# A change to a kernel

A Trainium2 kernel in Tile. Each change is traced through the code before it is run; then its result is given, and at the end why.

## The inputs

The reference program's inputs, by name, type and shape:

~~~text
x: float32 [8192, 32]
src: int32 [262144]
dst: int32 [262144]
edge_attr_32: float32 [262144, 32]
edge_attr_4: float32 [262144, 4]
edge_type_64: int32 [262144]
edge_weight: float32 [262144]
L0_gnn_weight: float32 [64, 32, 32]
L3_gnn_W1: float32 [32, 64]
L3_gnn_b1: float32 [64]
L3_gnn_W2: float32 [64, 256]
L3_gnn_b2: float32 [256]
L3_gnn_si_w0: float32 [8, 8]
L3_gnn_si_w1: float32 [8, 8]
~~~

## The kernel

This version passes the check below. Parts that the changes do not touch are left out, as marked.

~~~python
from contextlib import ExitStack
import numpy as np
import concourse.bacc as bacc
import concourse.bass as bass
import concourse.tile as tile
from concourse import mybir
from concourse._compat import with_exitstack
from concourse.bass_utils import run_bass_kernel_spmd
from concourse.masks import make_identity
FP = mybir.dt.float32
BF = mybir.dt.bfloat16
I32 = mybir.dt.int32
AF = mybir.ActivationFunctionType
OP = mybir.AluOpType
AX = mybir.AxisListType
PSUM = bass.MemoryType.PSUM
DRAM = bass.MemoryType.DRAM
P = 128
N = 8192
E = 262144
D = 32
R = 64
NB = N // P
EPS = 1e-5
ALPHA = 0.25
C110 = 1.0 / np.sqrt(3.0)
SI = 1.0 / np.sqrt(8.0)
TT = E // P
GT = 8
GG = TT // GT
WS = N // GG
WT = 32
LC = 8
NC = E // P
TG = 4
GE = TG * P
NPAD = NB * GE
NSLOT = E + NPAD
NG = NSLOT // GE
SG = 8
NSG = NG // SG
ST = SG * TG
NT = NSLOT // P
W = 40
BC = 16
CH = 64
CC = 512
NCC = P * D // CC
class Flow:
    def __init__(self, tc, engine, name):
        self.e, self.n, self.seen = engine, 0, {}
        self.sem = tc.alloc_semaphore(f"{name}_done")
    def after(self, *marks):
        for sem, n in filter(None, marks):
            if self.seen.get(id(sem), 0) < n:
                self.e.wait_ge(sem, n)
                self.seen[id(sem)] = n
        return self.e
    def mark(self, ins):
        ins.then_inc(self.sem, 1)
        self.n += 1
        self.seen_self = self.n
        return (self.sem, self.n)
class Landing:
    def __init__(self, tc, name):
        self.sem, self.n = tc.alloc_semaphore(name), 0
    def add(self, ins):
        ins.then_inc(self.sem, 16)
        self.n += 16
        return (self.sem, self.n)
    def mark(self):
        return (self.sem, self.n)
MS = 64
RG = 4
NU = N // 8
CB = 256
AW = 41200
U8 = mybir.dt.uint8
@with_exitstack
def in_order(ctx: ExitStack, tc, x, a, w0, w1, b1, w2, si, keep):
    nc = tc.nc
    dram = ctx.enter_context(tc.tile_pool(name="fdram", bufs=1, space=DRAM))
    const = ctx.enter_context(tc.tile_pool(name="fconst", bufs=1))
    pool = ctx.enter_context(tc.tile_pool(name="fps", bufs=1, space=PSUM))
    m = {}
    m["ytab"] = dram.tile([N * R, D], FP, name="fytab")
    m["xtab"] = dram.tile([N, D], FP, name="fxtab")
    m["hist"] = dram.tile([GG + 4, 8, 16], FP, name="fhist")
    m["amat"] = dram.tile([P, NU * 512], FP, name="famat")
    m["cmat"] = dram.tile([P, NU * 512], U8, name="fcmat")
    def sb(name, shape, dt=FP):
        m[name] = const.tile(shape, dt, name="f_" + name)
    sb("x_b", [P, NB, D])
    for name, dt in (("src", I32), ("row", I32), ("rel", FP)):
        sb(name, [P, TT], dt)
    sb("ident", [P, P])
    sb("shift", [P, 10 * WS])
    sb("iota_s", [P, P])
    sb("iota_b", [P, 16], BF)
    sb("stack", [P, D])
    sb("upper", [P, P])
    sb("small", [P, 8])
    sb("lnf", [P, 3, LC * D])
    sb("lns", [P, 4, LC])
    sb("arena", [P, AW])
    m["bank"] = pool.tile([P, 8, 512], FP, name="bank")
    res = keep.tile([P, NB, D], FP, name="x_a")
    m["x_a"] = res
    bad = keep.tile([1, 1], I32, name="bad")
    with tc.tile_critical():
        raw_layers(tc, x, a, w0, w1, b1, w2, si, m, bad)
    return res, bad
def raw_layers(tc, x, a, w0, w1, b1, w2, si, m, bad):
    nc = tc.nc
    PE, V, A, G, S = (Flow(tc, e, n) for e, n in ((nc.tensor, "pe"), (nc.vector, "dve"), (nc.scalar, "act"),
                                                  (nc.gpsimd, "pool"), (nc.sync, "sp")))
    bank, arena = m["bank"], m["arena"]
    x_a, x_b, src, row, rel = (m[k] for k in ("x_a", "x_b", "src", "row", "rel"))
    ident, shift, stack, small = (m[k] for k in ("ident", "shift", "stack", "small"))
    iota_s = m["iota_s"]
    ytab, xtab, hist, amat, cmat = (m[k] for k in ("ytab", "xtab", "hist", "amat", "cmat"))
    class Carve:
        def __init__(self, at=0):
            self.at = at
        def __call__(self, *shape, dt=FP, parts=P):
            n = int(np.prod(shape))
            words = n // {BF: 2, U8: 4}.get(dt, 1)
            v = arena[:parts, self.at:self.at + words]
            if dt != FP:
                v = v.bitcast(dt)
            self.at += words
            assert self.at <= AW, self.at
            if len(shape) == 2:
                v = v.rearrange("p (a b) -> p a b", b=shape[1])
            elif len(shape) == 3:
                v = v.rearrange("p (a b c) -> p a b c", b=shape[1], c=shape[2])
            elif len(shape) == 4:
                v = v.rearrange("p (a b c d) -> p a b c d", b=shape[1], c=shape[2], d=shape[3])
            return v
    def load(q, sem, dest, source):
        return Landing(tc, sem).add(q.e.dma_start(dest, source))
    def now(f):
        return (f.sem, f.n)
    def own(f, ins):
        mk = f.mark(ins)
        f.after(mk)
        return mk
    cut = Carve()
    meta_l = cut(P, 32, dt=BF)
    meta_k = cut(P, 32, dt=BF)
    meta_w = cut(P, 32)
    oh_l = cut(2, 16, P)
    oh_k = cut(2, 16, 2, 64)
    st_a = cut(2, 4, 2, 256)
    st_c = cut(2, 4, 2, 256, dt=U8)
    cut(1024)
    xg = cut(4, WT, D)
    oh = cut(4, GT, P, dt=BF)
    xp = cut(4, GT, 3, D, dt=BF)
    xr = cut(2, GT * D)
    win = cut(GG, D)
    end0 = cut.at
    cut = Carve(8192)
    rg = cut(64, MS, 3)
    rgi = rg.rearrange("p a b c -> p (a b c)").bitcast(I32).rearrange("p (a b c) -> p a b c", b=MS, c=3)
    cut = Carve(8192)
    nxt = cut(TT, dt=I32)
    base = cut(GG, GT, dt=I32)
    cut = Carve()
    oh_lo = cut(16 * GT, 16, 16, dt=BF)
    oh_hi = [cut(8 * GT, 16, 8, dt=BF)]
    dg = cut
    dg4, pre, idx, idx2 = dg(4, 64), dg(2, 64), dg(64, dt=I32), dg(64, dt=I32)
    NY = 5
    ys = cut(NY, 4, 512)
    w0_s = cut(R * D)
    xT = cut(NB // 4, P)
    oh_hi.append(cut(8 * GT, 16, 8, dt=BF))
    mask = cut(16, 16)
    c16 = cut(16, 16)
# ... lines 181 to 183 left out
    digits = x_b.rearrange("p d f -> p (d f)")
    hi_b = digits[:, 0:TT // 2].bitcast(BF)
    lo_b = digits[:, TT // 2:TT].bitcast(BF)
    iota = bank[:, 7, 0:P]
    w_ps = bank[:, 7, P:2 * P]
    x_ps = bank[:, 7, 2 * P:2 * P + GT * D]
    dsti = rel.bitcast(I32)
    x_in = load(A, "ld_xt", xT.rearrange("p j n -> p (j n)"), a["xT"])
    w_ld = Landing(tc, "ld_w0")
# ... lines 193 to 200 left out
    zm = V.mark(V.e.memset(z, 0.0))
    g2 = G.mark(G.e.iota(base, pattern=[[WS, GG], [0, GT]], base=-WS, channel_multiplier=0))
    g0 = G.mark(G.e.iota(iota_s, pattern=[[1, P]], base=0, channel_multiplier=0,
                         allow_small_or_imprecise_dtypes=True))
    own(G, G.e.memset(ident, 0.0))
    g1 = G.mark(G.e.affine_select(out=ident, in_=ident, compare_op=OP.not_equal, fill=1.0, base=0,
# ... lines 207 to 212 left out
    own(G, G.e.affine_select(out=mask, in_=mask, compare_op=OP.is_ge, fill=0.0, base=0,
                             pattern=[[0, 16], [-8, 16]], channel_multiplier=1))
    g4 = G.mark(G.e.affine_select(out=mask, in_=mask, compare_op=OP.is_ge, fill=0.0, base=7,
                                  pattern=[[0, 16], [8, 16]], channel_multiplier=-1))
    nm = G.mark(G.e.iota(node, pattern=[[1, 64]], base=0, channel_multiplier=64,
                         allow_small_or_imprecise_dtypes=True))
    eps, ok = small[:, 0:1], small[:, 2:6]
    V.e.memset(eps, EPS)
    V.e.memset(small[:, 1:2], 1.0)
    V.after(g0)
    V.e.tensor_copy(m["iota_b"], iota_s[:, 0:16])
    V.e.tensor_copy(iota, iota_s)
    V.after(g1, z0)
    V.e.tensor_copy(ids, ident)
    for q in range(4):
# ... lines 228 to 230 left out
    def beginnings():
        bf, xi = base.rearrange("p g t -> p (g t)"), x_a.rearrange("p d f -> p (d f)").bitcast(I32)
        V.after(dst_in, g2)
        own(V, V.e.tensor_tensor(bf, dsti, bf, op=OP.subtract))
        own(V, V.e.tensor_scalar(xi, bf, 15, None, op0=OP.bitwise_and))
        own(V, V.e.tensor_copy(lo_b.rearrange("p (n t g) -> p n t g", t=GT, g=16),
                               xi.rearrange("p (n g t) -> p n t g", t=GT, g=16)))
        own(V, V.e.tensor_scalar(xi, bf, 4, None, op0=OP.arith_shift_right))
        V.e.tensor_copy(hi_b.rearrange("p (n t g) -> p n t g", t=GT, g=16),
                        xi.rearrange("p (n g t) -> p n t g", t=GT, g=16))
        V.after(nxt_in)
        own(V, V.e.tensor_tensor(nxt, dsti, nxt, op=OP.is_gt))
        V.e.tensor_reduce(ok[:, 2:3], nxt, AX.X, OP.max)
        own(V, V.e.tensor_copy(rel, bf))
        for c in range(16):
            V.e.tensor_scalar(oh_lo[:, :, c, :], lo_b.rearrange("p (k g) -> p k g", g=16), float(c), None, op0=OP.is_equal)
        for h in range(2):
            n = 1024
            begun[h] = V.mark(V.e.tensor_tensor(oh_hi[h].rearrange("p k g c -> p (k g) c"),
                                                m["iota_b"][:, None, 0:8].to_broadcast([P, n, 8]),
                                                hi_b[:, n * h:n * (h + 1), None].to_broadcast([P, n, 8]), op=OP.is_equal))
        S.after(zm)
        h_ld = Landing(tc, "st_hist")
# ... lines 254 to 260 left out
        for k in range(8):
            PE.after(begun[k // 4], cm)
            for h in range(2):
                n = 2 * k + h
                for t in range(GT):
                    ins = PE.e.matmul(counts[:, h], oh_hi[n // 8][:, n % 8 * GT + t].rearrange("p g c -> p (g c)"),
                                      oh_lo[:, n * GT + t].rearrange("p c g -> p (c g)"),
# ... lines 268 to 293 left out
        vm = own(V, V.e.tensor_sub(pre[:, 1 - f, :], pre[:, f, :], deg))
# ... lines 295 to 327 left out
    def indirect(dest, table, ix):
        return G.e.indirect_dma_start(out=dest, out_offset=None, in_=table,
                                      in_offset=bass.IndirectOffsetOnAxis(ap=ix, axis=0))
# ... lines 331 to 336 left out
    for j in range(NB // 4):
        for c in range(4):
# ... lines 339 to 342 left out
            for h in range(2):
# ... lines 344 to 350 left out
                Q = A if busy or h == 0 else V
# ... lines 352 to 360 left out
    TP = 8
    g_ld = [[Landing(tc, f"gath{k}_{n}") for n in range(WT // TP)] for k in range(4)]
    LAG = 2
# ... lines 364 to 384 left out
    def normalize(l, c, acc, pm, x_in, x_out, x3=None):
# ... lines 386 to 391 left out
        vm = V.mark(V.e.tensor_sub(yc, y, lns[:, 1, :, None].to_broadcast([P, LC, D])))
        A.after(vm)
        V.after(A.mark(A.e.activation(sq, yc, AF.Square)))
        A.after(V.mark(V.e.tensor_reduce(lns[:, 2], sq, AX.X, OP.add)))
# ... lines 396 to 407 left out
        if l == 2:
            S.after(ln_last[0])
            x_st.add(S.e.dma_start(xtab.rearrange("(d p) f -> p d f", p=P)[:, ds, :], xo))
        return read
    def windows(c, acc, free):
        d0 = c * LC
# ... lines 414 to 424 left out
        for n, (j, lo, hi) in enumerate(todo):
            g0 = 4 * (d0 + lo) + j
            ins = PE.e.matmul(acc[:, lo * D:hi * D].rearrange("p (d f) -> p d f", f=D),
                              shift[:, P - WS * j:2 * P - WS * j], wv[:, g0 // 4:g0 // 4 + hi - lo, g0 % 4, :],
                              start=(n == 0), stop=(n == len(todo) - 1))
        return PE.mark(ins)
    def ready(c):
        return min(GG, 4 * (LC * (c + 1) - 1) + 5)
    def one_hot(o, t, n):
        return V.e.tensor_tensor(o, iota[:, None, :].to_broadcast([P, n, P]),
                                 rel[:, t:t + n, None].to_broadcast([P, n, P]), op=OP.is_equal)
    def slots():
        V.after(nm, begun["rec"])
        keyi, key = rgi[:, :, :, 1], rg[:, :, :, 1]
        srci, srcf = rgi[:, :, :, 0], rg[:, :, :, 0]
        hold = Carve(4096)(64, MS)
        holdi = hold.rearrange("p a b -> p (a b)").bitcast(I32).rearrange("p (a b) -> p a b", b=MS)
        own(V, V.e.tensor_copy(key, keyi))
        V.e.tensor_scalar(holdi, srci, 7, None, op0=OP.arith_shift_right)
        own(V, V.e.tensor_tensor(key, key, node[:, :, None].to_broadcast([P, 64, MS]), op=OP.subtract))
        own(V, V.e.tensor_scalar(key, key, 0.0, 1000.0, op0=OP.not_equal, op1=OP.mult))
        own(V, V.e.tensor_scalar(srci, srci, 127, None, op0=OP.bitwise_and))
        V.e.tensor_copy(srcf, srci)
        own(V, V.e.tensor_copy(hold, holdi))
        vm = V.mark(V.e.tensor_tensor(key, key, hold, op=OP.add))
        PE.after(vm)
        free = [None] * 4
        n = 0
        for f, dest in ((0, meta_l), (1, meta_k), (2, meta_w)):
            for k4 in range(8):
                b = n % 4
                n += 1
                PE.after(free[b])
                for k in range(4):
                    kp = 4 * k4 + k
                    ins = PE.e.transpose(bank[:, 3 + b, k * P:(k + 1) * P],
                                         rg[:, 2 * kp:2 * kp + 2, :, f].rearrange("p h s -> p (h s)"), ident)
                pm = PE.mark(ins)
                A.after(pm)
                free[b] = A.mark(A.e.activation(dest[:, :, 4 * k4:4 * k4 + 4].rearrange("p n k -> p k n"),
                                                bank[:, 3 + b, :].rearrange("p (k n) -> p k n", n=P), AF.Copy))
        return now(A)
    acc_free = [None]
    oh_used = [None, None]
# ... lines 469 to 471 left out
    units = [0]
    def matrices(i):
        b, pp, k0 = i % 2, i // 2, 16 * (i % 2)
        WB = 8
        if i % WB == 0:
            n = min(WB * 16, CB * 16 - i * 16)
            V.after(now(V))
            own(V, V.e.tensor_copy(w_ps[:, 0:n], meta_w.rearrange("p n k -> p (n k)")[:, i * 16:i * 16 + n]))
        V.after(oh_used[b])
        own(V, V.e.tensor_tensor(oh_k[:, b, :, 0, :], iota[:, None, 0:64].to_broadcast([P, 16, 64]),
                                 meta_k[:, pp, k0:k0 + 16, None].to_broadcast([P, 16, 64]), op=OP.is_equal))
        V.e.tensor_tensor(oh_l[:, b], iota[:, None, :].to_broadcast([P, 16, P]),
                          meta_l[:, pp, k0:k0 + 16, None].to_broadcast([P, 16, P]), op=OP.is_equal)
        wo = (i % WB) * 16
        vm = V.mark(V.e.tensor_tensor(oh_k[:, b, :, 1, :], oh_k[:, b, :, 0, :],
                                      w_ps[:, wo:wo + 16, None].to_broadcast([P, 16, 64]), op=OP.mult))
        PE.after(vm)
        for q in range(4):
            bk = [2 + (2 * units[0] + h) % 5 for h in range(2)]
            PE.after(*(bank_free[b5] for b5 in bk))
            for j in range(4):
                for h in range(2):
                    hs_ = slice(64 * h, 64 * h + 64)
                    ins = PE.e.matmul(bank[:, bk[h], P * j:P * (j + 1)],
                                      oh_l[hs_, b, 4 * q + j, :], oh_k[hs_, b, 4 * q + j].rearrange("p c s -> p (c s)"),
                                      start=True, stop=True)
            pm = PE.mark(ins)
            A.after(pm, st_ld[b].mark() if q == 0 and st_ld[b].n else None)
            for h in range(2):
                sjc = bank[:, bk[h], :].rearrange("p (j c s) -> p c s j", c=2, s=64)
                A.e.activation(st_c[:, b, q, h].rearrange("p (s j) -> p s j", j=4), sjc[:, 0], AF.Copy)
                bank_free[bk[h]] = am = A.mark(A.e.activation(st_a[:, b, q, h].rearrange("p (s j) -> p s j", j=4), sjc[:, 1], AF.Copy))
            units[0] += 1
        oh_used[b] = pm
        S.after(am)
        st_ld[b].add(S.e.dma_start(amat[:, 2048 * i:2048 * (i + 1)], st_a[:, b].rearrange("p u h c -> p (u h c)")))
        st_ld[b].add(S.e.dma_start(cmat[:, 2048 * i:2048 * (i + 1)], st_c[:, b].rearrange("p u h c -> p (u h c)")))
    NS = TT // WT
    NO = 4
    oh_free = [None] * NO
    agg_free = [freed[0], freed[0]]
    G.after(r0, *y_done)
    V.after(*y_done)
    PE.after(*freed)
    FIRST = 8
    made = 0
    done = 0
    per = 4
    AHEAD = 12
    landed = {}
    sums_of = {}
    made_at = [None]
    upper16 = -65536
    def fetch_rows(g, h, let):
        if g < GG:
            G.after(let)
            gathers(ytab, row, g * GT // WT, g * GT % WT + h * GT // 2, GT // 2)
            if h == 1:
                landed[g] = under_way[-1]
    def parts(g):
        k, t0, u = g * GT // WT % 4, g * GT % WT, g % 4
        xv = xg[:, k, t0:t0 + GT, :].rearrange("p t f -> p (t f)")
        r = xr[:, g % 2]
        pi = x_ps.bitcast(I32)
        part = [xp[:, u, :, c, :] for c in range(3)]
        tf = lambda v: v.rearrange("p (t f) -> p t f", f=D)
        V.after(landed[g], prev_parts[0])
        own(V, V.e.tensor_scalar(pi, xv.bitcast(I32), upper16, None, op0=OP.bitwise_and))
        V.e.tensor_copy(part[0], tf(x_ps))
        taken[k][g % 4] = own(V, V.e.tensor_tensor(r, xv, x_ps, op=OP.subtract))
        own(V, V.e.tensor_scalar(pi, r.bitcast(I32), upper16, None, op0=OP.bitwise_and))
        V.e.tensor_copy(part[1], tf(x_ps))
        prev_parts[0] = V.mark(V.e.tensor_tensor(part[2], tf(r), tf(x_ps), op=OP.subtract))
        return prev_parts[0]
    def bank_out(n):
        V.after(sums_of[per * n + per - 1])
        agg_free[n % 2] = vm = V.mark(V.e.tensor_reduce(
            win[:, per * n:per * (n + 1), :], bank[:, n % 2, 0:per * 3 * D].rearrange("p (g c f) -> p g f c", c=3, f=D),
            AX.X, OP.add))
        return vm
    prev_parts = [None]
    for g in range(AHEAD):
        for h in range(2):
            fetch_rows(g, h, None)
    for g in range(GG + 2):
        if g >= 2 and (g - 2) % per == per - 1:
            vm = bank_out((g - 2) // per)
            while done < NB // LC and ready(done) <= g - 1:
                acc = bank[:, (g - 2) // per % 2, 0:LC * D]
                agg_free[(g - 2) // per % 2] = vm = normalize(0, done, acc, windows(done, acc, (vm,)), x_a, x_b)
                done += 1
        if g >= GG:
            continue
        h, bk, c = g % NO, (g // per) % 2, g % per
        if g == FIRST // 2:
            V.after(slots(), x_in)
        V.after(oh_free[h])
        one_hot(oh[:, h], g * GT, GT)
        PE.after(parts(g))
        if c == 0:
            PE.after(agg_free[bk])
        for t in range(GT):
            ins = PE.e.matmul(bank[:, bk, 3 * c * D:3 * (c + 1) * D], oh[:, h, t, :],
                              xp[:, g % 4, t].rearrange("p c f -> p (c f)"), start=(t == 0), stop=(t == GT - 1))
        oh_free[h] = sums_of[g] = PE.mark(ins)
        fetch_rows(g + AHEAD, 0, sums_of[g])
        if g >= FIRST:
            upto = min(CB, (g - FIRST + 1) * CB // (GG - FIRST - 4))
            while made < upto:
                matrices(made)
# ... lines 582 to 585 left out
    cut = Carve()
    buf = [cut(16384), cut(16384)]
    x3 = cut(NB, 3 * D, dt=BF)
    sums = cut(2, 512)
    TOP = cut.at
# ... lines 591 to 602 left out
    u8 = [buf[0][:, 8192 * k:8192 * (k + 1)].bitcast(U8) for k in range(2)]
    ring = [buf[1][:, 4096 * k:4096 * (k + 1)].bitcast(BF) for k in range(4)]
    def bring(n):
        if n < len(seq):
            l, c = seq[n]
            b = n % 2
            if l == 1:
                S.after(*(last_made if n == 0 else end if n == 1 else (buf_free[b],)))
                land[n] = m_ld[b].add(S.e.dma_start(buf[b], amat[:, c * 16384:(c + 1) * 16384]))
            else:
                S.after(buf_free[0], *(cast.get(c - 2, [None])[-1] or ()))
                land[n] = c_ld[c % 2].add(S.e.dma_start(u8[c % 2], cmat[:, c * 32768:(c + 1) * 32768]))
# ... lines 615 to 630 left out
    def self_part(j):
        xv = x_b[:, 4 * j:4 * j + 4, :].rearrange("p d f -> p (d f)")
        u = j % 2
        if j == 0:
            V.after(si_in)
            own_part[0] = V.mark(V.e.tensor_scalar(sis, si_s, float(SI), None, op0=OP.mult))
        PE.after(ln_last[0], zf[u], own_part[0])
        tm = PE.mark(PE.e.transpose(bank[:, 4 + u, 0:P], xv, ident))
        A.after(tm)
        zx_in[j] = A.mark(A.e.activation(zx[:, u], bank[:, 4 + u, 0:P], AF.Copy))
    def self_rest(j):
        xv = x_b[:, 4 * j:4 * j + 4, :].rearrange("p d f -> p (d f)")
        u = j % 2
        PE.after(zx_in[j], zf[1 - u])
        V.after(PE.mark(PE.e.matmul(bank[:, 6, 0:P], zx[:, u], sis, start=True, stop=True)))
        zf[u] = V.mark(V.e.tensor_add(z[:, 4 * j:4 * j + 4, :].rearrange("p d f -> p (d f)"), bank[:, 6, 0:P], xv))
# ... lines 647 to 661 left out
    SHARE = (0, 48, 104, 128)
# ... lines 663 to 740 left out
    cut = Carve()
# ... lines 742 to 753 left out
    a1 = cut(8, 8)
    vm = cut(2, WT, 3, 8)
    MW = 344
    NP, NO = 6, 6
# ... lines 758 to 760 left out
    red = cut(2, 4, 8)
    oh = cut(NO, 4, P)
    r1 = cut(24)
    assert cut.at <= TOP
    S.after(*free)
    V.after(*free)
    c_ld = Landing(tc, "ld_c")
    for q in range(4):
        c_ld.add(S.e.dma_start(w1_s[q * D:(q + 1) * D, :], w1))
    for h in range(2):
# ... lines 771 to 777 left out
    NQ = TT // 4
    G.after(x_st.mark())
    batch = {}
    def fetch(s):
        k = s % 3
        S.after(ef_free[k], sh_free[k])
        e_in = e_ld[k].add(S.e.dma_start(ef[:, k], a["ea32"][:, 2 * s:2 * s + 2, :]))
        s_in = s_ld[k].add(S.e.dma_start(sh[:, k].rearrange("p t c -> p (t c)"),
                                         a["ea4"][:, 4 * s * WT:4 * (s + 1) * WT]))
        batch[s] = dict(e=e_in, s=s_in)
    AHEAD = 8
    rows = {}
    factor = {}
    def fetch_rows(q):
        if q < NQ:
            G.after(quad.get(q - AHEAD, {}).get("w"))
            rows[q // 2] = gathers(xtab, src, q // 8, q % 8 * 4, 4)
# ... lines 795 to 829 left out
    def w_bank():
        k = nxt[0] % 2
        nxt[0] += 1
        return k, bank[:, 3 + 2 * k:5 + 2 * k, :].rearrange("p b (h c) -> p (b h) c", c=256)
# ... lines 834 to 880 left out
        ins = None
# ... lines 882 to 937 left out
def any_order(ctx: ExitStack, tc, x, src, dst, ea32, ea4, et, ew, w0, w1, b1, w2, si, out):
    nc = tc.nc
    V, A, G, T = nc.vector, nc.scalar, nc.gpsimd, nc.tensor
    dram = ctx.enter_context(tc.tile_pool(name="dram", bufs=1, space=DRAM))
    const = ctx.enter_context(tc.tile_pool(name="const", bufs=1))
    recs = dram.tile([NSLOT, W], FP, name="recs")
    ytab = dram.tile([N * R, D], FP, name="ytab")
    xtabs = [dram.tile([N, D], FP, name=f"xtab{i}") for i in range(3)]
    parts = [dram.tile([NG, P, D], FP, name=f"parts{i}") for i in range(4)]
    ident = const.tile([P, P], FP, name="ident")
    make_identity(nc, ident)
    iota_n = const.tile([P, P], FP, name="iota_n")
    G.iota(iota_n, pattern=[[1, P]], base=0, channel_multiplier=0, allow_small_or_imprecise_dtypes=True)
    iota_p = const.tile([P, 1], FP, name="iota_p")
    G.iota(iota_p, pattern=[[0, 1]], base=0, channel_multiplier=1, allow_small_or_imprecise_dtypes=True)
    eps = const.tile([P, 1], FP, name="eps")
    V.memset(eps, EPS)
    ones_f = const.tile([P, P], FP, name="ones_f")
    V.memset(ones_f, 1.0)
    gsel = const.tile([P, 5, NB], FP, name="gsel")
    with ExitStack() as ph:
        big = ph.enter_context(tc.tile_pool(name="big", bufs=1))
        wk = ph.enter_context(tc.tile_pool(name="wk", bufs=2))
        rp = ph.enter_context(tc.tile_pool(name="rp", bufs=3))
        ps = ph.enter_context(tc.tile_pool(name="ps", bufs=1, space=PSUM))
        dst_i = big.tile([P, NC], I32, name="dst_i")
        nc.sync.dma_start(dst_i, dst.rearrange("(p c) -> p c", p=P))
        src_i = big.tile([P, NC], I32, name="src_i")
        A.dma_start(src_i, src.rearrange("(p c) -> p c", p=P))
        et_i = big.tile([P, NC], I32, name="et_i")
        A.dma_start(et_i, et.rearrange("(p c) -> p c", p=P))
        ew_s = big.tile([P, NC], FP, name="ew_s")
        nc.sync.dma_start(ew_s, ew.rearrange("(p c) -> p c", p=P))
        bk_i = big.tile([P, NC], I32, name="bk_i")
        V.tensor_scalar(bk_i, dst_i, 7, None, op0=OP.arith_shift_right)
        bk = big.tile([P, NC], BF, name="bk")
        V.tensor_copy(bk, bk_i)
        lo_i = big.tile([P, NC], I32, name="lo_i")
        V.tensor_scalar(lo_i, dst_i, 127, None, op0=OP.bitwise_and)
        cnt = big.tile([P, NB], FP, name="cnt")
        for b in range(NB):
            eq = wk.tile([P, NC], BF, name="eq")
            V.tensor_scalar(eq, bk, float(b), None, op0=OP.is_equal, op1=OP.add, accum_out=cnt[:, b:b + 1])
        upper = big.tile([P, P], FP, name="upper")
        V.tensor_scalar(upper, iota_n, iota_p, None, op0=OP.is_gt)
        upper_b = big.tile([P, P], BF, name="upper_b")
        V.tensor_copy(upper_b, upper)
        ones_b = big.tile([P, P], BF, name="ones_b")
        V.memset(ones_b, 1.0)
        def groups_of(shape, n, name):
            i = big.tile(shape, I32, name=name + "_i")
            V.tensor_scalar(i, n, float(GE - 1), None, op0=OP.add)
            j = big.tile(shape, I32, name=name + "_j")
            V.tensor_scalar(j, i, GE.bit_length() - 1, None, op0=OP.arith_shift_right)
            f = big.tile(shape, FP, name=name)
            V.tensor_copy(f, j)
            return f
        nb_ps = ps.tile([NB, P], FP, name="pa")
        T.matmul(nb_ps, cnt, ones_f, start=True, stop=True)
        pg = groups_of([NB, P], nb_ps, "pg")
        gs_ps = ps.tile([P, NB], FP, name="pa")
        T.matmul(gs_ps, pg, upper[:NB, :NB], start=True, stop=True)
        gstart = big.tile([P, NB], FP, name="gstart")
        V.tensor_copy(gstart, gs_ps)
        ge_ps = ps.tile([P, NB], FP, name="pa")
        T.matmul(ge_ps, pg, ident[:NB, :NB], start=True, stop=True)
        gend = big.tile([P, NB], FP, name="gend")
        V.tensor_add(gend, gstart, ge_ps)
        gid = big.tile([P, 5], FP, name="gid")
        G.iota(gid, pattern=[[P, 5]], base=0, channel_multiplier=1, allow_small_or_imprecise_dtypes=True)
        for c in range(5):
            lt = big.tile([P, NB], FP, name="lt")
            V.tensor_scalar(lt, gend, gid[:, c:c + 1], None, op0=OP.is_gt)
            V.scalar_tensor_tensor(gsel[:, c, :], gstart, gid[:, c:c + 1], lt, op0=OP.is_le, op1=OP.mult)
        nn_ps = ps.tile([P, 1], FP, name="pa")
        cnt2 = big.tile([P, NB, 2], FP, name="cnt2")
        V.tensor_copy(cnt2, cnt[:, :, None].to_broadcast([P, NB, 2]))
        T.matmul(nn_ps, cnt2.rearrange("p b h -> p (b h)"), ones_f[:, :1], start=True, stop=True)
        pn = big.tile([P, 2], FP, name="pn")
# ... lines 1017 to 1019 left out
        half = big.tile([P, NB, 2], FP, name="half")
        G.iota(half, pattern=[[2, NB], [0, 2]], base=0, channel_multiplier=0, allow_small_or_imprecise_dtypes=True)
        par_i = big.tile([P, 1], I32, name="par_i")
        G.iota(par_i, pattern=[[0, 1]], base=0, channel_multiplier=1)
        par_j = big.tile([P, 1], I32, name="par_j")
        V.tensor_scalar(par_j, par_i, 1, None, op0=OP.bitwise_and)
        par = big.tile([P, 1], FP, name="par")
        V.tensor_copy(par, par_j)
        even = big.tile([P, 1], FP, name="even")
        V.tensor_scalar(even, par, -1.0, 1.0, op0=OP.mult, op1=OP.add)
        m2 = big.tile([P, P], FP, name="m2")
        V.tensor_scalar(m2, half.rearrange("p b h -> p (b h)"), iota_p, even, op0=OP.is_gt, op1=OP.mult)
        pre_ps = ps.tile([P, 2], FP, name="pa")
        T.matmul(pre_ps, m2, pn, start=True, stop=True)
        pre = big.tile([P, 2], FP, name="pre")
        V.tensor_copy(pre, pre_ps)
        tot_ps = ps.tile([P, 1], FP, name="pa")
        T.matmul(tot_ps, even.to_broadcast([P, P]), pn[:, 0:1], start=True, stop=True)
        sc = big.tile([P, 8], FP, name="sc")
# ... lines 1039 to 1041 left out
        bix = big.tile([P, 1], FP, name="bix")
# ... lines 1043 to 1045 left out
        V.tensor_scalar(s_(4), s_(3), float(GE), s_(2), op0=OP.mult, op1=OP.add)
# ... lines 1047 to 1049 left out
        jv = big.tile([P, half_ge], FP, name="jv")
        G.iota(jv, pattern=[[1, half_ge]], base=0, channel_multiplier=0, allow_small_or_imprecise_dtypes=True)
        V.tensor_scalar(s_(7), par, float(half_ge), None, op0=OP.mult)
        jw = big.tile([P, half_ge], FP, name="jw")
        V.tensor_scalar(jw, jv, s_(7), None, op0=OP.add)
        used = big.tile([P, half_ge], FP, name="used")
        V.tensor_scalar(used, jw, s_(1), s_(6), op0=OP.is_lt, op1=OP.mult)
        ppos = big.tile([P, half_ge], I32, name="ppos")
        V.scalar_tensor_tensor(ppos, jw, s_(5), used, op0=OP.add, op1=OP.add)
        prec = big.tile([P, W], FP, name="prec")
        V.memset(prec, 0.0)
        V.memset(prec[:, 2:3], float(P))
        def scatter(pos, rec):
            st = G.indirect_dma_start(
                out=recs[:, :], out_offset=bass.IndirectOffsetOnAxis(ap=pos, axis=0), in_=rec, in_offset=None)
            tc.declare_no_dep(st.ins, group="recs", reason="each edge has a row of its own")
            tc.add_to_no_dep_group("recs", st.ins)
        iota_b = big.tile([P, NB, BC], BF, name="iota_b")
        G.iota(iota_b, pattern=[[1, NB], [0, BC]], base=0, channel_multiplier=0, allow_small_or_imprecise_dtypes=True)
        before = big.tile([P, BC, BC], BF, name="before")
        V.tensor_tensor(before, iota_n[:, :BC, None].to_broadcast([P, BC, BC]),
                        iota_n[:, None, :BC].to_broadcast([P, BC, BC]), op=OP.is_gt)
        w0_s = big.tile([D, R * D], FP, name="w0_s")
        nc.sync.dma_start(w0_s, w0)
        x_t = big.tile([P, NB, D], FP, name="x_t")
        A.dma_start(x_t, x.rearrange("(j p) d -> p j d", p=P))
        def table(j):
            tp = ps.tile([D, P], FP, name="pt")
            T.transpose(tp, x_t[:, j, :], ident)
            xT = wk.tile([D, P], FP, name="xT")
            A.activation(xT, tp, AF.Copy)
            yp = ps.tile([P, R * D], FP, name="py")
            for k in range(4):
                T.matmul(yp[:, k * 512:(k + 1) * 512], xT, w0_s[:, k * 512:(k + 1) * 512], start=True, stop=True)
            ys = wk.tile([P, R * D], FP, name="ys")
            A.activation(ys, yp, AF.Copy)
            nc.sync.dma_start(ytab[j * P * R:(j + 1) * P * R, :].rearrange("(p r) d -> p (r d)", p=P), ys)
        run = wk.tile([P, NB], FP, name="run")
        V.tensor_scalar(run, gstart, float(GE), None, op0=OP.mult)
        ea32_v = ea32.rearrange("(p c) d -> p c d", p=P)
        ea4_v = ea4.rearrange("(p c) d -> p c d", p=P)
        for ch in range(NC // CH):
            cs = slice(ch * CH, (ch + 1) * CH)
            e32 = rp.tile([P, CH, D], FP, name="e32", bufs=2)
            nc.sync.dma_start(e32, ea32_v[:, cs, :])
            e4 = rp.tile([P, CH, 4], FP, name="e4", bufs=2)
            A.dma_start(e4, ea4_v[:, cs, :])
            rec = rp.tile([P, CH, W], FP, name="rec")
# ... lines 1098 to 1105 left out
            pw = wk.tile([P, nk, BC, BC], BF, name="pw")
# ... lines 1107 to 1111 left out
            pos = wk.tile([P, nk, BC], FP, name="pos")
            V.tensor_reduce(pos, pw, AX.X, OP.add)
            sel = wk.tile([P, nk, BC], FP, name="sel")
            for k in range(nk):
                oh = wk.tile([P, NB, BC], BF, name="oh")
                V.tensor_tensor(oh, iota_b, bkc[:, k, None, :].to_broadcast([P, NB, BC]), op=OP.is_equal)
                s = wk.tile([P, NB], BF, name="s")
                with nc.allow_low_precision(reason="whole numbers up to 16"):
                    V.tensor_reduce(s, oh, AX.X, OP.add)
                pp = ps.tile([P, 2, NB], FP, name="pp", bufs=2)
                T.matmul(pp[:, 0], upper_b, s, start=True, stop=True)
                T.matmul(pp[:, 1], ones_b, s, start=True, stop=True)
                base = wk.tile([P, NB], FP, name="base")
                V.tensor_add(base, run, pp[:, 0])
                nrun = wk.tile([P, NB], FP, name="run")
                V.tensor_add(nrun, run, pp[:, 1])
                run = nrun
                pr = wk.tile([P, NB, BC], FP, name="pr")
                V.tensor_tensor(pr, oh, base[:, :, None].to_broadcast([P, NB, BC]), op=OP.mult)
                V.tensor_reduce(sel[:, k], pr.rearrange("p b c -> p c b"), AX.X, OP.add)
            posi = wk.tile([P, CH], I32, name="posi", bufs=3)
# ... lines 1133 to 1139 left out
    keep = ctx.enter_context(tc.tile_pool(name="keep", bufs=1))
    meta = keep.tile([P, NT, 4], FP, name="meta")
    xa = keep.tile([NB, P * D], FP, name="xa")
    xb = keep.tile([NB, P * D], FP, name="xb")
    nc.sync.dma_start(xa, x.rearrange("(b n) d -> b (n d)", b=NB))
    recs_v = recs.rearrange("(g p t) w -> p g (t w)", p=P, t=TG)
    def gather(dest, table, idx):
        G.indirect_dma_start(out=dest, out_offset=None, in_=table,
                             in_offset=bass.IndirectOffsetOnAxis(ap=idx, axis=0))
    def layer(l, table, x_in, x_out):
        with ExitStack() as ph:
            sb = ph.enter_context(tc.tile_pool(name=f"sb{l}", bufs=2))
            pst = ph.enter_context(tc.tile_pool(name=f"ps{l}", bufs=1, space=PSUM))
            if l == 3:
                w1_s = sb.tile([P, TG, 64], FP, name="w1_s", bufs=1)
# ... lines 1155 to 1157 left out
                b1_s = sb.tile([64, 1], FP, name="b1_s", bufs=1)
                nc.sync.dma_start(b1_s, b1)
                w2_s = sb.tile([65, 256], FP, name="w2_s", bufs=1)
                nc.sync.dma_start(w2_s, w2)
                hts = []
                for k in range(3):
                    h = sb.tile([65, TG, P], FP, name=f"h{k}", bufs=1)
                    V.memset(h[64:65], 1.0)
                    hts.append(h)
            for g in range(NSG):
                ts = slice(g * ST, (g + 1) * ST)
                gs = slice(g * SG, (g + 1) * SG)
                if l in (0, 3):
                    rc = sb.tile([P, ST, W], FP, name="rc", bufs=3)
# ... lines 1172 to 1174 left out
                idx = sb.tile([P, ST], I32, name="idx", bufs=3)
                V.tensor_copy(idx, meta[:, ts, 1 if l == 0 else 0])
                xg = sb.tile([P, ST, D], FP, name="xg", bufs=3)
                for t in range(ST):
                    gather(xg[:, t, :], table[:, :], idx[:, t:t + 1])
                if l == 1:
                    msg = sb.tile([P, ST, D], FP, name="msg")
# ... lines 1182 to 1186 left out
                agg = pst.tile([P, SG, D], FP, name="agg", bufs=2)
                for q in range(SG):
                    oh = sb.tile([P, TG, P], FP, name="oh", bufs=4)
# ... lines 1190 to 1194 left out
                ag = sb.tile([P, SG, D], FP, name="ag")
                A.activation(ag, agg, AF.Copy)
                A.dma_start(parts[l][gs].rearrange("g n d -> n g d"), ag)
        with ExitStack() as ph:
            sb = ph.enter_context(tc.tile_pool(name=f"ln{l}", bufs=2))
            pst = ph.enter_context(tc.tile_pool(name=f"lnps{l}", bufs=2, space=PSUM))
            pv = parts[l].rearrange("g n d -> g (n d)")
            if l == 3:
                si_s = sb.tile([P, P], FP, name="si_s", bufs=1)
# ... lines 1204 to 1206 left out
                sis = sb.tile([P, P], FP, name="sis", bufs=1)
                V.tensor_scalar(sis, si_s, float(SI), None, op0=OP.mult)
            for c in range(NCC):
                cs = slice(c * CC, (c + 1) * CC)
                nn = CC // D
                pt = sb.tile([P, 5, CC], FP, name="pt")
                nc.sync.dma_start(pt[:, 0:4, :], pv[0:4 * P, cs].rearrange("(a p) f -> p a f", p=P))
                A.dma_start(pt[0:NG - 4 * P, 4, :], pv[4 * P:, cs])
                acc = pst.tile([NB, CC], FP, name="acc")
# ... lines 1216 to 1218 left out
                y = sb.tile([NB, nn, D], FP, name="y")
                yf = y.rearrange("b n d -> b (n d)")
                V.tensor_add(yf, acc, x_in[:, cs])
                if l == 3:
                    xt_p = pst.tile([P, 4, NB], FP, name="xt_p")
                    for q in range(4):
                        T.transpose(xt_p[:, q, :], x_in[:, c * CC + q * P:c * CC + (q + 1) * P], ident[:NB, :NB])
                    xt = sb.tile([P, 4, NB], FP, name="xt")
                    A.activation(xt, xt_p, AF.Copy)
                    sip = pst.tile([NB, CC], FP, name="sip")
# ... lines 1229 to 1231 left out
                st = sb.tile([NB, 4, nn], FP, name="st")
                V.tensor_reduce(st[:, 0], y, AX.X, OP.add)
                V.tensor_scalar(st[:, 1], st[:, 0], 1.0 / D, None, op0=OP.mult)
                yc = sb.tile([NB, nn, D], FP, name="yc")
                V.tensor_sub(yc, y, st[:, 1, :, None].to_broadcast([NB, nn, D]))
                sq = sb.tile([NB, nn, D], FP, name="sq")
                A.activation(sq, yc, AF.Square)
                V.tensor_reduce(st[:, 2], sq, AX.X, OP.add)
                sd = sb.tile([NB, nn], FP, name="sd")
# ... lines 1241 to 1246 left out
    def edge_products(sb, pst, g, rc, xg, w1_s, b1_s, w2_s, hts):
        sh = sb.tile([P, ST, 4], FP, name="sh")
        V.tensor_scalar(sh, rc[:, :, 4:8], ALPHA, None, op0=OP.mult)
        shc = sb.tile([P, ST, 3], FP, name="shc")
        V.tensor_scalar(shc, rc[:, :, 5:8], float(ALPHA * C110), None, op0=OP.mult)
        v = xg[:, :, 8:].rearrange("p t (i m) -> p t i m", m=3)
        a0 = sb.tile([P, ST, 16], FP, name="a0")
        V.tensor_tensor(a0[:, :, 0:8], xg[:, :, 0:8], sh[:, :, 0:1].to_broadcast([P, ST, 8]), op=OP.mult)
        vs = sb.tile([P, ST, 8, 3], FP, name="vs")
        V.tensor_tensor(vs, v, shc[:, :, None, :].to_broadcast([P, ST, 8, 3]), op=OP.mult)
        V.tensor_reduce(a0[:, :, 8:16], vs, AX.X, OP.add)
        vm = sb.tile([P, ST, 3, 8], FP, name="vm")
        V.tensor_tensor(vm.rearrange("p t m i -> p t (m i)").rearrange("p t (m i) -> p t i m", i=8), v,
                        sh[:, :, None, 0:1].to_broadcast([P, ST, 8, 3]), op=OP.mult)
        msg = sb.tile([P, ST, D], FP, name="msg")
        red = sb.tile([P, ST, 4, 8], FP, name="red")
        ea = sb.tile([P, ST * D], FP, name="ea")
        A.activation(ea.rearrange("p (t f) -> p t f", f=D), rc[:, :, 8:], AF.Copy)
        for q in range(SG):
            qs = slice(q * TG, (q + 1) * TG)
            ef_p = pst.tile([P, P], FP, name="ef_p")
            T.transpose(ef_p, ea[:, q * P:(q + 1) * P], ident)
            ef = sb.tile([P, P], FP, name="ef")
            A.activation(ef, ef_p, AF.Copy)
            h_p = pst.tile([64, TG, P], FP, name="h_p")
# ... lines 1272 to 1275 left out
            w_p = pst.tile([P, TG, 256], FP, name="w_p", bufs=2)
            for t in range(TG):
                T.matmul(w_p[:, t, :], h[:, t, :], w2_s, start=True, stop=True)
            p0 = sb.tile([P, TG, 8, 16], FP, name="p0")
# ... lines 1280 to 1282 left out
            p1 = sb.tile([P, TG, 4, 64], FP, name="p1")
# ... lines 1284 to 1291 left out
        tm = sb.tile([P, ST, 8, 3], FP, name="tm")
# ... lines 1293 to 1302 left out
def gnn_kernel(ctx: ExitStack, tc, x, src, dst, ea32, ea4, et, ew, w0, w1, b1, w2, si, laid, out):
    nc = tc.nc
    keep = ctx.enter_context(tc.tile_pool(name="result", bufs=1))
    res, bad = in_order(tc, x, laid, w0, w1, b1, w2, si, keep)
    n_bad = nc.values_load(bad[0:1, 0:1], min_val=0, max_val=P)
    with tc.If(n_bad == 0) as fits:
        nc.sync.dma_start(out.rearrange("(d p) f -> p d f", p=P), res)
    with fits.Else():
        any_order(tc, x, src, dst, ea32, ea4, et, ew, w0, w1, b1, w2, si, out)
def kernel(**inputs):
# ... lines 1313 to 1332 left out
    rec = np.concatenate([rec, np.tile(np.array([0, N, 0], np.int32), (MS, 1))]).view(np.float32).reshape(-1, RG * 3)
# ... lines 1334 to 1339 left out
    args = [nc.dram_tensor(k, v.shape, mybir.dt.from_np(v.dtype), kind="ExternalInput").ap()
            for k, v in arrays.items()]
    more = {k[5:]: nc.dram_tensor(k, v.shape, mybir.dt.from_np(v.dtype), kind="ExternalInput").ap()
            for k, v in laid.items()}
    out = nc.dram_tensor("out_x", (N, D), FP, kind="ExternalOutput").ap()
# ... lines 1345 to 1349 left out
~~~

## The check

Each version is built for the chip and then run in the instruction-level simulator with its race detector on. The run must end, and the outputs must be finite and agree with the reference within bounds. A version can fail by a data race, a semaphore race, a deadlock, NaN or inf, wrong values, a read of memory that it has not written, or a refusal by the build. The simulator fills memory that was never written with NaN and refuses most reads of bytes that still belong to an earlier tile. Tile gives a tile its slot at its first write; tiles of one tag take their slots in the order in which the code first writes them, while other ready work may be reordered; a deadlock over slots is found when the kernel is built.

## Change 1, to the kernel above

~~~diff
--- before.py
+++ after.py
@@ -74,6 +74,7 @@
 RG = 4
 NU = N // 8
 CB = 256
+WB = 8
 AW = 41200
 U8 = mybir.dt.uint8
 @with_exitstack
@@ -97,6 +98,7 @@
     sb("shift", [P, 10 * WS])
     sb("iota_s", [P, P])
     sb("iota_b", [P, 16], BF)
+    sb("pair", [P, P, 2], BF)
     sb("stack", [P, D])
     sb("upper", [P, P])
     sb("small", [P, 8])
@@ -149,13 +151,16 @@
     meta_l = cut(P, 32, dt=BF)
     meta_k = cut(P, 32, dt=BF)
     meta_w = cut(P, 32)
-    oh_l = cut(2, 16, P)
-    oh_k = cut(2, 16, 2, 64)
+    oh_l = cut(2, 8, P, 2, dt=BF)
+    oh_k = cut(2, 8, 4 * 64, 2, dt=BF).rearrange("p b k (w s) r -> p b k w s r", s=64)
     st_a = cut(2, 4, 2, 256)
     st_c = cut(2, 4, 2, 256, dt=U8)
-    cut(1024)
+    rel_b = cut(TT, dt=BF)
+    w_p = cut(3, WB * 16, dt=BF)
+    w_r = cut(2, WB * 16)
+    cut(2048 + 1024 - 1024 - 192 * WB // 8 - 256 * WB // 8)
     xg = cut(4, WT, D)
-    oh = cut(4, GT, P, dt=BF)
+    oh = cut(4, GT // 2, P, 2, dt=BF)
     xp = cut(4, GT, 3, D, dt=BF)
     xr = cut(2, GT * D)
     win = cut(GG, D)
@@ -185,7 +190,9 @@
     hi_b = digits[:, 0:TT // 2].bitcast(BF)
     lo_b = digits[:, TT // 2:TT].bitcast(BF)
     iota = bank[:, 7, 0:P]
-    w_ps = bank[:, 7, P:2 * P]
+    iota2 = bank[:, 7, 0:P].bitcast(BF).rearrange("p (c r) -> p c r", r=2)
+    w_ps = [bank[:, 7, P:2 * P], bank[:, 0, 384:384 + WB * 8]]
+    wv_ = [w_ps[0].bitcast(BF)[:, 0:P], w_ps[0].bitcast(BF)[:, P:2 * P], w_ps[1].bitcast(BF)]
     x_ps = bank[:, 7, 2 * P:2 * P + GT * D]
     dsti = rel.bitcast(I32)
     x_in = load(A, "ld_xt", xT.rearrange("p j n -> p (j n)"), a["xT"])
@@ -221,7 +228,9 @@
     V.e.memset(small[:, 1:2], 1.0)
     V.after(g0)
     V.e.tensor_copy(m["iota_b"], iota_s[:, 0:16])
-    V.e.tensor_copy(iota, iota_s)
+    pair = m["pair"]
+    own(V, V.e.tensor_copy(pair, iota_s[:, :, None].to_broadcast([P, P, 2])))
+    V.e.tensor_copy(iota, pair.rearrange("p c r -> p (c r)").bitcast(FP))
     V.after(g1, z0)
     V.e.tensor_copy(ids, ident)
     for q in range(4):
@@ -430,6 +439,11 @@
         return PE.mark(ins)
     def ready(c):
         return min(GG, 4 * (LC * (c + 1) - 1) + 5)
+    def pairs(o, c, v):
+        n = v.shape[-1] // 2
+        return V.e.tensor_tensor(o, iota2[:, None, 0:c].to_broadcast([P, n, c, 2]),
+                                 v.rearrange("p (n r) -> p n r", r=2)[:, :, None, :].to_broadcast([P, n, c, 2]),
+                                 op=OP.is_equal)
     def one_hot(o, t, n):
         return V.e.tensor_tensor(o, iota[:, None, :].to_broadcast([P, n, P]),
                                  rel[:, t:t + n, None].to_broadcast([P, n, P]), op=OP.is_equal)
@@ -472,19 +486,28 @@
     units = [0]
     def matrices(i):
         b, pp, k0 = i % 2, i // 2, 16 * (i % 2)
-        WB = 8
         if i % WB == 0:
-            n = min(WB * 16, CB * 16 - i * 16)
+            n = WB * 16
+            w = meta_w.rearrange("p n k -> p (n k)")[:, i * 16:i * 16 + n]
+            r, up = w_r[:, 0, 0:n], w_r[:, 1, 0:n]
+            ri, upi = r.bitcast(I32), up.bitcast(I32)
             V.after(now(V))
-            own(V, V.e.tensor_copy(w_ps[:, 0:n], meta_w.rearrange("p n k -> p (n k)")[:, i * 16:i * 16 + n]))
+            own(V, V.e.tensor_scalar(upi, w.bitcast(I32), upper16, None, op0=OP.bitwise_and))
+            V.e.tensor_copy(w_p[:, 0], up)
+            own(V, V.e.tensor_tensor(r, w, up, op=OP.subtract))
+            own(V, V.e.tensor_scalar(upi, ri, upper16, None, op0=OP.bitwise_and))
+            V.e.tensor_copy(w_p[:, 1], up)
+            own(V, V.e.tensor_tensor(w_p[:, 2], r, up, op=OP.subtract))
+            wi = w_p.rearrange("p c n -> p (c n)").bitcast(I32)
+            V.e.tensor_scalar(w_ps[0].bitcast(I32), wi[:, 0:n], -1, None, op0=OP.bitwise_and)
+            own(V, V.e.tensor_scalar(w_ps[1].bitcast(I32), wi[:, n:n + n // 2], -1, None, op0=OP.bitwise_and))
         V.after(oh_used[b])
-        own(V, V.e.tensor_tensor(oh_k[:, b, :, 0, :], iota[:, None, 0:64].to_broadcast([P, 16, 64]),
-                                 meta_k[:, pp, k0:k0 + 16, None].to_broadcast([P, 16, 64]), op=OP.is_equal))
-        V.e.tensor_tensor(oh_l[:, b], iota[:, None, :].to_broadcast([P, 16, P]),
-                          meta_l[:, pp, k0:k0 + 16, None].to_broadcast([P, 16, P]), op=OP.is_equal)
+        own(V, pairs(oh_k[:, b, :, 0], 64, meta_k[:, pp, k0:k0 + 16]))
+        pairs(oh_l[:, b], P, meta_l[:, pp, k0:k0 + 16])
         wo = (i % WB) * 16
-        vm = V.mark(V.e.tensor_tensor(oh_k[:, b, :, 1, :], oh_k[:, b, :, 0, :],
-                                      w_ps[:, wo:wo + 16, None].to_broadcast([P, 16, 64]), op=OP.mult))
+        for c in range(3):
+            wc = wv_[c][:, wo:wo + 16].rearrange("p (n r) -> p n r", r=2)[:, :, None, :].to_broadcast([P, 8, 64, 2])
+            vm = V.mark(V.e.tensor_tensor(oh_k[:, b, :, 1 + c], oh_k[:, b, :, 0], wc, op=OP.mult))
         PE.after(vm)
         for q in range(4):
             bk = [2 + (2 * units[0] + h) % 5 for h in range(2)]
@@ -492,9 +515,12 @@
             for j in range(4):
                 for h in range(2):
                     hs_ = slice(64 * h, 64 * h + 64)
-                    ins = PE.e.matmul(bank[:, bk[h], P * j:P * (j + 1)],
-                                      oh_l[hs_, b, 4 * q + j, :], oh_k[hs_, b, 4 * q + j].rearrange("p c s -> p (c s)"),
-                                      start=True, stop=True)
+                    k8, k2 = (4 * q + j) // 2, (4 * q + j) % 2
+                    o = bank[:, bk[h], P * j:P * (j + 1)]
+                    PE.e.matmul(o, oh_l[hs_, b, k8, :, k2], oh_k[hs_, b, k8, 0:2, :, k2].rearrange("p w s -> p (w s)"),
+                                start=True, stop=False)
+                    PE.e.matmul(o[:, 64:P], oh_l[hs_, b, k8, :, k2], oh_k[hs_, b, k8, 2, :, k2], start=False, stop=False)
+                    ins = PE.e.matmul(o[:, 64:P], oh_l[hs_, b, k8, :, k2], oh_k[hs_, b, k8, 3, :, k2], start=False, stop=True)
             pm = PE.mark(ins)
             A.after(pm, st_ld[b].mark() if q == 0 and st_ld[b].n else None)
             for h in range(2):
@@ -512,6 +538,7 @@
     agg_free = [freed[0], freed[0]]
     G.after(r0, *y_done)
     V.after(*y_done)
+    own(V, V.e.tensor_copy(rel_b, rel))
     PE.after(*freed)
     FIRST = 8
     made = 0
@@ -566,12 +593,12 @@
         if g == FIRST // 2:
             V.after(slots(), x_in)
         V.after(oh_free[h])
-        one_hot(oh[:, h], g * GT, GT)
+        pairs(oh[:, h], P, rel_b[:, g * GT:(g + 1) * GT])
         PE.after(parts(g))
         if c == 0:
             PE.after(agg_free[bk])
         for t in range(GT):
-            ins = PE.e.matmul(bank[:, bk, 3 * c * D:3 * (c + 1) * D], oh[:, h, t, :],
+            ins = PE.e.matmul(bank[:, bk, 3 * c * D:3 * (c + 1) * D], oh[:, h, t // 2, :, t % 2],
                               xp[:, g % 4, t].rearrange("p c f -> p (c f)"), start=(t == 0), stop=(t == GT - 1))
         oh_free[h] = sums_of[g] = PE.mark(ins)
         fetch_rows(g + AHEAD, 0, sums_of[g])
@@ -764,6 +791,7 @@
     assert cut.at <= TOP
     S.after(*free)
     V.after(*free)
+    own(V, V.e.tensor_copy(iota, iota_s))
     c_ld = Landing(tc, "ld_c")
     for q in range(4):
         c_ld.add(S.e.dma_start(w1_s[q * D:(q + 1) * D, :], w1))
~~~

### Trace

1. The hunks in diff order.
 - Global `WB = 8` is added; the local one in `matrices` goes.
 - `sb("pair", [P, P, 2], BF)`: a new SBUF constant of 512 B per partition.
 - The arena carve changes: `oh_l` and `oh_k` become bf16; `rel_b`, `w_p` and `w_r` are new; the filler grows; `oh` is paired.
 - `iota2` is a bf16 view of bank 7; `w_ps` is split over bank 7 and bank 0 columns 384:448; `wv_` holds three views.
 - The bank 7 `iota` is filled with packed pairs.
 - A helper `pairs` is added.
 - `matrices` splits the weight into three bf16 parts, with three products and three matmuls per (j, h).
 - `rel_b` is copied from `rel` before the window loop.
 - `one_hot` is replaced by `pairs` in that loop, and the lhsT indexing changes.
 - The fp32 `iota` is restored before the last phase.

2. SBUF space. The arena is 41200*4 = 164800 B. `x_a`, `x_b`, `src`, `row` and `rel` take 5*8192 = 40960. The rest is ident 512, shift 1280, iota_s 512, iota_b 32, stack 128, upper 512, small 32, lnf 3072, lns 128 and `bad` about 32, together 6240. That is 212000, and 212512 with `pair`. The usable space is about 212,800, so the printed tiles fit with about 300 B left.

3. Carve sizes. The old `oh_l`, `oh_k` and filler were 4096+4096+1024 = 9216 words. The new ones are 2048 (`oh_l`), 4096 (`oh_k`), 1024 (`rel_b`), 192 (`w_p`), 256 (`w_r`), and a filler of 2048-192-256 = 1600. The sum is again 9216, so `xg` and everything after it keep their offsets. What lies between did move.

4. Offsets inside that stretch.
 - `meta_l` 0..2048, `meta_k` ..4096, `meta_w` ..8192.
 - `oh_l` 8192..10240, `oh_k` ..14336.
 - `st_a` has 2*4*2*256 = 4096 words: 14336..18432. `st_c` has 1024: 18432..19456.
 - `rel_b` is 2048 bf16 = 1024 words: 19456..20480.
 - `w_p` ..20672, `w_r` ..20928, filler ..22528.

 Does another live carve share `rel_b`? `cut = Carve(8192); rg = cut(64, MS, 3)` has 64*64*3 = 12288 words, so it covers 8192..20480. Its last 1024 words are exactly `rel_b`, i.e. records from node index (19456-8192)/192 = 58.67 up to 64 on every partition. In the old layout `rg` covered `oh_l`, `oh_k` and `st_a`, which printed code first writes in `matrices`, after `slots`.

5. Lifetimes of the two. `own(V, V.e.tensor_copy(rel_b, rel))` runs before the loop, behind `V.after(*y_done)`. `slots()` runs at `g == FIRST // 2`, g = 4. It begins with `V.after(nm, begun["rec"])`, then reads `keyi`, `srci` and later `rg[..., f]` over all 64 nodes. The records must therefore be in `rg` by g = 4, and `rel_b` is read at every g from 0 to 255 by `pairs(oh[:, h], P, rel_b[:, g * GT:(g + 1) * GT])`.
 - If the record load lands before the copy, the copy overwrites the tail of the records.
 - If it lands after, it overwrites `rel_b`.
 - In both cases `own(V, V.e.tensor_copy(key, keyi))` and `V.e.tensor_copy(srcf, srci)` rewrite fields 1 and 0 in the shared words at g = 4, so `rel_b` is spoiled for later groups.

6. Does anything order the record load against the copy? The load is in left-out lines. The printed wait of V for it is `begun["rec"]` inside `slots`, after the copy in V's queue; the copy waits on `y_done`, which is named for the table stores. The Trainium skill's DMA page says that only the full count of a DMA's own completion semaphore shows that its data landed. No printed line makes V wait for that before writing `rel_b`. This is a write against a write on the same bytes with no printed order. Even if a left-out line ordered it, the values would be wrong.

7. Bank 0. `w_ps[1]` is `bank[:, 0, 384:448]`. The window sums use columns 0:384 and the normalisation accumulator 0:256, so the bytes are disjoint, and `start=True` clears only bits. Are the engines apart? At g = 8, bk = (8//4)%2 = 0. PE is released by `PE.after(parts(g))` and issues eight matmuls into bank 0. V goes straight on to `matrices(0)`, where `V.after(now(V))` waits only for V, and writes `w_ps[1]`. Then `wv_[2]`, in bank 0, is read for c = 2. `oh_used[b]` comes from unit i-2 and is None at first. At g = 16, again bank 0, `oh_used` comes from an earlier group's PE work, so it does not cover the matmuls of group 16 either.

8. The Trainium skill's PSUM page states that a TensorE write and a VectorE access on one bank and quadrant at the same time collide even at disjoint columns, and that guarding is by bank and quadrant. No semaphore orders them here. It is a second unordered pair, on about half the groups; whether it overlaps in time depends on speed.

9. Operand legality. PSUM writes are fp32 (`iota`) or int32 (`w_ps`), both 4 bytes wide. `wi` is 192 words: 128 go to `w_ps[0]` and 64 to `w_ps[1]`. `wv_` yields three runs of 128 bf16. `pairs` has one PSUM and one SBUF input, and so have the products. Its patterns have three free dimensions with a zero step in the middle, as in `any_order`. The builder has no visible cause to refuse.

10. Matmul arithmetic. For i = 0, q = 0, j = 0: `k8 = 0`, `k2 = 0`; at q = 3, j = 3, `k8 = 7`, `k2 = 1`. The first matmul covers 128 columns with `start=True`, setting those bits; the next two add into `o[:, 64:P]`. The next j clears the bank's bits, when the earlier sums are complete. Both operands are bf16. The three weight parts rebuild the fp32 weight. This part is sound.

11. Packed `iota`. Value c becomes two equal bf16 halves, exact up to 127. The fp32 copy moves normal numbers or zero. `own(V, V.e.tensor_copy(iota, iota_s))` restores it before the last phase. Uses in left-out lines between cannot be checked.

12. Weighing. The overlap of `rel_b` with `rg` is certain by arithmetic, so a pass is very unlikely. It is met before or at g = 4, as the record load against V's unordered copy. The bank 0 conflict follows at g = 8. Wrong values would remain at the end if the detector accepted both. The forecast is a data race, with wrong values as the alternative.

Verdict before the run: it fails with a data race (chance of passing: 5 in 100).

### Result

The version failed with a data race.

~~~text
RaceCondition: Single-core race (core 0)
WRITE(f_arena_85) without proper synchronization with prior op WRITE(f_arena_85) that updates ld_rec to 944, but this WRITE only waited on ld_rec >= 0. The prior op is SDMA packets on SWDGE queue 0 (qPoolDynamic) engines 0,1,2,3,4,5,6,7,8,9,10,11,12,13,14,15 (#58 on engine 0).
Prior Instruction I-1353 :  PL DMACopy out=[dt.float32@f_arena_85_set+19328:[[41200, 128], [1, 192]]] in=[dt.float32@laid_rec_set:[[192, 65537], [1, 192]], dt.int32@f_arena_85_set+20922:[[41200, 128], [1, 1]], R[Pool_last_index_1351]] queue=qPoolDynamic mode=Copy oob_is_err=True cce_op=AluOpType.bypass single_packet=False ant_dge_precooked=False  update:S[ld_rec]+=16
Current Instruction I-1531 : DVE TensorCopy wait:S[st_y4]>=192 out=[dt.bfloat16@f_arena_85_set+38912:[[82400, 128], [1, 2048]]] in=[dt.float32@f_rel_74_set:[[2048, 128], [1, 2048]]]  update:S[dve_done]++1
~~~

## Trying a fix

Steps 4 to 6 found this: `ld_rec` at 944 is the record load into word 19328 (192 words, to 19520), and I-1531 is the `rel_b` copy at bf16 element 38912, word 19456. It waited on `st_y4`, never on `ld_rec`. Moving `rel_b` behind the filler gives words 21504..22528, past `rg`. Step 8's bank 0 slot also goes.

~~~diff
--- before.py
+++ after.py
@@ -156,8 +156,8 @@
     st_a = cut(2, 4, 2, 256)
     st_c = cut(2, 4, 2, 256, dt=U8)
-    rel_b = cut(TT, dt=BF)
     w_p = cut(3, WB * 16, dt=BF)
     w_r = cut(2, WB * 16)
     cut(2048 + 1024 - 1024 - 192 * WB // 8 - 256 * WB // 8)
+    rel_b = cut(TT, dt=BF)
     xg = cut(4, WT, D)
     oh = cut(4, GT // 2, P, 2, dt=BF)
@@ -192,6 +192,6 @@
     iota = bank[:, 7, 0:P]
     iota2 = bank[:, 7, 0:P].bitcast(BF).rearrange("p (c r) -> p c r", r=2)
-    w_ps = [bank[:, 7, P:2 * P], bank[:, 0, 384:384 + WB * 8]]
-    wv_ = [w_ps[0].bitcast(BF)[:, 0:P], w_ps[0].bitcast(BF)[:, P:2 * P], w_ps[1].bitcast(BF)]
+    w_ps = bank[:, 7, P:2 * P]
+    wv_ = [w_ps.bitcast(BF)[:, 0:P], w_ps.bitcast(BF)[:, P:2 * P], w_p[:, 2]]
     x_ps = bank[:, 7, 2 * P:2 * P + GT * D]
     dsti = rel.bitcast(I32)
@@ -500,6 +500,5 @@
             own(V, V.e.tensor_tensor(w_p[:, 2], r, up, op=OP.subtract))
             wi = w_p.rearrange("p c n -> p (c n)").bitcast(I32)
-            V.e.tensor_scalar(w_ps[0].bitcast(I32), wi[:, 0:n], -1, None, op0=OP.bitwise_and)
-            own(V, V.e.tensor_scalar(w_ps[1].bitcast(I32), wi[:, n:n + n // 2], -1, None, op0=OP.bitwise_and))
+            own(V, V.e.tensor_scalar(w_ps.bitcast(I32), wi[:, 0:n], -1, None, op0=OP.bitwise_and))
         V.after(oh_used[b])
         own(V, pairs(oh_k[:, b, :, 0], 64, meta_k[:, pp, k0:k0 + 16]))
~~~

The new `rel_b` words lie inside the first `ys` buffer, whose stores `V.after(*y_done)` has awaited; `xg` still starts at 22528. `w_p` and `w_r` move into the tail of `rg`, but are first written after `slots` and its wait on A. The third weight part is read from SBUF, behind `own`, so V leaves bank 0 alone. What remains is a left-out use of the packed `iota` or of the filler; a pass is more likely than not. Chance of passing: 76 in 100.

The patched version passed the check.

The run confirms that the moved `rel_b` and the SBUF operand pass together; the patched version was not run on a chip. It cures the reported overlap and adds no wait. Given up is the PSUM copy of the third weight part. The bank 0 hunk was not tested alone. "V leaves bank 0 alone" is false: V still reads it in `bank_out`, behind `V.after(sums_of[...])`. That `y_done` covers the stores rests on left-out lines.

## Why change 1 failed

The deciding rule is this: a write to bytes that an earlier DMA writes must be ordered after that DMA's data has landed, in this kernel by a wait for its full count or by a chain of waits. The Trainium skill's DMA page gives the reason: only the full count shows that the data has landed. In the kernel before the change, the shared words belonged to `st_a`, first written in `matrices`, after `slots`. On a chip whichever write lands last destroys the other, and `slots()` rewrites fields 0 and 1 there while later groups still read `rel_b`; this follows from the code, not run.

The trace in hindsight. Steps 4 to 6 decided it, and their offsets hold when recounted. The message settles step 6's doubt about an unseen ordering: nothing had made the copy wait for the record load. Step 11 left the uses of `iota` in left-out lines open, and the pass of the patched version shows no harm from them under this check. Step 9 misplaces one zero step: in the `iota2` operand of `pairs` it is in the outermost free dimension, not in the middle; nothing turned on it. The failing run ended before the bank 0 conflict of steps 7 and 8 could show, and the patch removed it untested, so it stays likely by the printed waits, not shown by a run.

To carry over. When a change puts or moves a buffer in a hand-carved arena, list every other `Carve(...)` view over those words and check that each one's writes and reads are ordered before the buffer's first write or after its last read.
